# A change to a kernel

A Trainium2 kernel in raw Bass. Each change is traced through the code before it is run; then its result is given, and at the end why.

## The inputs

From the reference program:

~~~python
kernel_name = 'mk_adj_ffn_d1_adj_r2_12a894'
_drawn_inputs = setup_inputs
def setup_inputs(seed: int=0):
    np.random.seed(seed)
    _w = jnp.asarray
    def _rec_inputs():
        import jax
        import jax.numpy as jnp
        _gk = jax.random.key(seed)
        x = -0.0005207 + 1.001 * jax.random.normal(jax.random.fold_in(_gk, 1), (4096, 128), jnp.float32)
        _a = jax.random.bernoulli(jax.random.fold_in(_gk, 2), 0.00195312, (4096, 4096))
        _af = _a.astype(jnp.float32)
        adj = _af
        return (x, adj)
    x, adj = _rec_inputs()
    def _L0_gnn_setup():
        import jax, jax.numpy as jnp
        import numpy as np
        N, M, D = (4096, 4096, 128)
        GAMMA = 0.1
        NEG = -9000000000000000.0
        XAVIER_GAIN = 1.414
        key = jax.random.key(seed)
        k1, k2, k3, k4, k5 = jax.random.split(key, 5)
        input1 = jax.random.normal(k1, (N, D), dtype=jnp.float32)
        input2 = jax.random.normal(k2, (M, D), dtype=jnp.float32)
        adj = (jax.random.uniform(k3, (N, M)) < 0.004).astype(jnp.float32)
        std = XAVIER_GAIN * float(np.sqrt(2.0 / (D + 1)))
        a1 = jax.random.normal(k4, (D, 1), dtype=jnp.float32) * std
        a2 = jax.random.normal(k5, (D, 1), dtype=jnp.float32) * std
        return {'input1': input1, 'input2': input2, 'adj': adj, 'a1': a1, 'a2': a2}
    _L0_gnn_all = _L0_gnn_setup()
    _L0_gnn_in = {k: v for k, v in _L0_gnn_all.items() if k in ('input2', 'a1', 'a2')}
    del _L0_gnn_all
    def _L0_ffn_setup():
        import jax, jax.numpy as jnp
        import numpy as np
        IN_CH = 128
        OUT_CH = 128
        key = jax.random.key(seed)
        kx, kw, kb = jax.random.split(key, 3)
        x = jax.random.normal(kx, (8, 2048, IN_CH), dtype=jnp.float32)
        bound = 1.0 / np.sqrt(IN_CH)
        weight = jax.random.uniform(kw, (OUT_CH, IN_CH), dtype=jnp.float32, minval=-bound, maxval=bound)
        bias = jax.random.uniform(kb, (OUT_CH,), dtype=jnp.float32, minval=-bound, maxval=bound)
        return {'x': x, 'weight': weight, 'bias': bias}
    _L0_ffn_all = _L0_ffn_setup()
    _L0_ffn_in = {k: v for k, v in _L0_ffn_all.items() if k in ('weight', 'bias')}
    del _L0_ffn_all
    return {'x': x, 'adj': adj, 'L0_gnn_input2': _L0_gnn_in['input2'], 'L0_gnn_a1': _L0_gnn_in['a1'], 'L0_gnn_a2': _L0_gnn_in['a2'], 'L0_ffn_weight': _L0_ffn_in['weight'], 'L0_ffn_bias': _L0_ffn_in['bias']}
def setup_inputs(seed=0):
    import zlib
    import numpy as np
    out = dict(_drawn_inputs(seed))
    spreads = {}
    factors = {'L0_ffn_bias': 3.466}
    for name, (base, spread) in spreads.items():
        noise = np.random.default_rng([zlib.crc32(name.encode()), seed]).standard_normal(out[name].shape)
        drawn = base * np.exp(spread * noise) if base else spread * noise
        out[name] = jnp.asarray(drawn.astype(out[name].dtype))
    for name, factor in factors.items():
        out[name] = (out[name] * factor).astype(out[name].dtype)
    return out
~~~

## The kernel

This version passes the check below. Parts that the changes do not touch are left out, as marked.

~~~python
from contextlib import ExitStack
from math import log
import concourse.bass as bass
from concourse import mybir
ALU = mybir.AluOpType
ACT = mybir.ActivationFunctionType
AX = mybir.AxisListType
F32 = mybir.dt.float32
F16 = mybir.dt.float16
I32 = mybir.dt.int32
BF16 = mybir.dt.bfloat16
P = 128
N, M, D = 4096, 4096, 128
TILES = 2
CHUNK = TILES * P
CHUNKS = N // CHUNK
JT = M // P
QUARTERS = 4
QJ = JT // QUARTERS
RJ = 6
RJ0 = 4
WC = D + 1
EPS = 1e-5
SLOPE = 0.2
GAMMA = 0.1
WSCALE = 4096.0
LOSCALE = 2048.0
STEEP = -1e30
TINY = 1e-30
EPI = 7
PRE = 7
S2_RANGE = 17.0
RANGE_AT = CHUNKS - 2
IN2_LIMIT = 65000.0
IN2_FLOOR = 16.0
NEG = 9e15
GEN = 31
def gnn_ffn(nc, x, adj, in2, a1, a2, w_t, bias, s1_rows, out):
    with ExitStack() as ctx:
        def sb(name, shape, dt):
            return ctx.enter_context(nc.sbuf_tensor(name, shape, dt))
        def ps(name, shape, dt):
            return ctx.enter_context(nc.psum_tensor(name, shape, dt))
        def sem(name):
            return ctx.enter_context(nc.semaphore(name))
        stage = sb("stage", [P, QUARTERS, QJ * CHUNK], F32)
        adj_b = [sb(f"adj_b{b}", [P, JT, CHUNK], BF16) for b in range(2)]
# ... lines 48 to 51 left out
        w_y, w_u, w_v = [w[:, :].rearrange("p (t a b) -> p t a b", a=2, b=WC) for w in weights]
# ... lines 53 to 61 left out
        o_buf = [late[:, 3 + b, :] for b in range(2)]
# ... lines 63 to 69 left out
        ident = sb("ident", [P, P], F32)
# ... lines 71 to 82 left out
        x_pre = [sb(f"x_pre{b}", [P, TILES, D], F32) for b in range(2)]
# ... lines 84 to 89 left out
        pre_s1 = [sb(f"pre_s1_{b}", [P, TILES], F32) for b in range(2)]
# ... lines 91 to 93 left out
        s1_bc = [sb(f"s1_bc{b}", [P, CHUNK], F32) for b in range(2)]
# ... lines 95 to 108 left out
        acc_y = [ps(f"acc_y{t}", [P, 512], F32) for t in range(TILES)]
        acc_u = [ps(f"acc_u{t}", [P, 512], F32) for t in range(TILES)]
        acc_v = [ps(f"acc_v{t}", [P, 512], F32) for t in range(TILES)]
        turned = ps("turned", [P, 512], F32)
        small = ps("small", [P, 512], F32)
        xnt_ps = turned[:, 0:CHUNK]
        ffn_ps = small[:, 0:CHUNK]
        outside_ps = small[0:1, CHUNK:CHUNK + 1]
        def as_f32(buf):
            return buf[:, :, :].rearrange("p a b -> p (a b)").bitcast(F32).rearrange(
                "p (q r) -> p q r", q=2)
        halves = [as_f32(plus[0]), as_f32(plus[1])]
        gen_e = [halves[q // 2][:, q % 2, :] for q in range(QUARTERS)]
        halves_m = [as_f32(minus[0]), as_f32(minus[1])]
# ... lines 123 to 132 left out
        ffn_w_landed = sem("ffn_w_landed")
        adj_landed = [sem(f"adj_landed{q}") for q in range(QUARTERS)]
        xpre_landed = [sem(f"xpre_landed{b}") for b in range(2)]
        xres_landed = [sem(f"xres_landed{b}") for b in range(2)]
        out_stored = [sem(f"out_stored{b}") for b in range(2)]
        s1_stored = [sem(f"s1_stored{b}") for b in range(2)]
        s1_landed = [sem(f"s1_landed{b}") for b in range(2)]
        consts_ready = sem("consts_ready")
        ident_zeroed = sem("ident_zeroed")
        waits_apart = sem("waits_apart")
        range_step = sem("range_step")
        range_ops = sem("range_ops")
        outside_summed = sem("outside_summed")
# ... lines 146 to 173 left out
        pre_pool = sem("pre_pool")
        pre_scaled = sem("pre_scaled")
        ac_ready = sem("ac_ready")
        cast_done = sem("cast_done")
        steep_done = sem("steep_done")
        plus_ready = sem("plus_ready")
# ... lines 180 to 184 left out
        y_done = sem("y_done")
        lin_step = sem("lin_step")
        y_left = sem("y_left")
# ... lines 188 to 196 left out
        out_ready = sem("out_ready")
        def cols(tile):
            return slice(tile * P, (tile + 1) * P)
        def run_slots(eng, slot):
            for c in range(4):
                slot(c, c % 2)
            with eng.Fori(2, CHUNKS // 2 - 1) as pair:
                slot(2 * pair, 0)
                slot(2 * pair + 1, 1)
            slot(CHUNKS - 2, 0)
            slot(CHUNKS - 1, 1)
        def landed(n, b):
            return 16 * (n // 2 + 1) if isinstance(n, int) else 8 * (n - b) + 16
        def inner(c):
            return not isinstance(c, int) or c >= 1
        def ahead(c, k):
            return not isinstance(c, int) or c + k < CHUNKS
        def wait_apart(eng, signal, value):
            eng.wait_ge(signal, value)
            eng.sem_inc(waits_apart)
        def range_left(eng):
            eng.wait_ge(outside_ready, 1)
            return eng.value_load(outside[0:1, 0:1], min_val=0, max_val=P)
        block = ctx.enter_context(nc.Block())
        @block.sync
        def _(sp):
            def load_adj(n, q):
                sp.dma_start(stage[:, q, :], adj[n, q]).then_inc(adj_landed[q], 16)
            def store_s1(n, b):
                sp.wait_ge(pre_pool, PRE * n + 3)
                sp.dma_start(s1_rows[n].rearrange("(t p) -> p t", p=P), pre_s1[b][:, :],
                             allow_slow_non_contiguous=True).then_inc(s1_stored[b], 16)
            def spread_s1(n, b):
                sp.wait_ge(s1_stored[b], landed(n, b))
                if not isinstance(n, int) or n >= 2:
                    sp.wait_ge(steep_done, 4 * n - 4)
                    sp.wait_ge(plus_ready, 4 * n - 4)
                sp.dma_start(s1_bc[b][:, :], s1_rows[n].partition_broadcast(P)).then_inc(s1_landed[b], 16)
            sp.dma_start(a2_bc[:, :], a2.partition_broadcast(P)).then_inc(a2_landed, 16)
            sp.dma_start(in2_f[:, 0:QJ, :], in2[:, 0]).then_inc(in2_landed[0], 16)
            sp.dma_start(a1_bc[:, :], a1.partition_broadcast(P)).then_inc(a1_landed, 16)
            for b in range(2):
                sp.dma_start(x_pre[b][:, :, :], x[b]).then_inc(xpre_landed[b], 16)
            for q in range(1, QUARTERS):
                sp.dma_start(in2_f[:, q * QJ:(q + 1) * QJ, :], in2[:, q]).then_inc(in2_landed[q], 16)
            load_adj(0, 0)
            load_adj(0, 1)
            store_s1(0, 0)
            load_adj(0, 2)
            spread_s1(0, 0)
            load_adj(0, 3)
            sp.dma_start(x_res[0][:, :, :], x[0]).then_inc(xres_landed[0], 16)
            sp.dma_start(wt_sb[:, :], w_t).then_inc(ffn_w_landed, 16)
            sp.dma_start(bias_bc[:, :], bias.partition_broadcast(P)).then_inc(ffn_w_landed, 16)
            for q in range(QUARTERS):
                sp.wait_ge(cast_done, q + 1)
                load_adj(1, q)
                if q == 1:
                    store_s1(1, 1)
                if q == 2:
                    spread_s1(1, 1)
            def slot(c, b):
                if ahead(c, 2):
                    sp.wait_ge(pre_scaled, c + 1)
                    sp.dma_start(x_pre[b][:, :, :], x[c + 2]).then_inc(xpre_landed[b], 16)
                if ahead(c, 1):
                    if inner(c):
                        sp.wait_ge(y_left, 2 * c)
                    sp.dma_start(x_res[1 - b][:, :, :], x[c + 1]).then_inc(xres_landed[1 - b], 16)
                if ahead(c, 2):
                    for q in range(QUARTERS):
                        sp.wait_ge(cast_done, 4 * c + 5 + q)
                        load_adj(c + 2, q)
                        if q == 1:
                            store_s1(c + 2, b)
                        if q == 2:
                            spread_s1(c + 2, b)
                if inner(c):
                    sp.wait_ge(out_ready, c)
                    sp.dma_start(out[c - 1], o_buf[1 - b]).then_inc(out_stored[1 - b], 16)
            run_slots(sp, slot)
            last = (CHUNKS - 1) % 2
            sp.wait_ge(out_ready, CHUNKS)
            sp.dma_start(out[CHUNKS - 1], o_buf[last]).then_inc(out_stored[last], 16)
            count = range_left(sp)
            for b in range(2):
                sp.wait_ge(out_stored[b], 16 * CHUNKS // 2)
            with sp.If(count != 0):
                sp.dma_start(gen_in2[:, :, 0:D], in2.rearrange("p q j d -> p (q j) d")).then_inc(gen_weights, 16)
                with sp.Fori(0, CHUNKS) as n:
                    for q in range(QUARTERS):
                        sp.dma_start(stage[:, q, :], adj[n, q]).then_inc(gen_loaded, 16)
                    sp.dma_start(s1_bc[0][:, :], s1_rows[n].partition_broadcast(P)).then_inc(gen_loaded, 16)
                    sp.dma_start(x_res[0][:, :, :], x[n]).then_inc(gen_loaded, 16)
                    sp.wait_ge(gen_step, GEN * n + GEN)
                    sp.dma_start(out[n], o_buf[0]).then_inc(gen_stored, 16)
                    wait_apart(sp, gen_stored, 16 * n + 16)
        @block.gpsimd
        def _(pool):
            nc.gpsimd.memset(ident[:, :], 0.0).then_inc(ident_zeroed, 1)
            nc.gpsimd.memset(ones[:, :], 1.0)
            nc.gpsimd.memset(neg_half[:, :], -0.5)
# ... lines 299 to 301 left out
            def row_sums(n, b):
                wait_apart(pool, pre_moments, TILES * (n + 1))
                nc.gpsimd.tensor_scalar(pre_var[:, :], pre_mv[:, :, 1], EPS, None,
                                        ALU.add).then_inc(pre_pool, 1)
                pool.wait_ge(pre_pool, PRE * n + 1)
                nc.gpsimd.tensor_tensor(pre_rstd[b][:, :], pre_var[:, :], neg_half[:, :],
                                        ALU.pow).then_inc(pre_pool, 1)
                pool.wait_ge(pre_pool, PRE * n + 2)
                pool.wait_ge(pre_scaled, n + 1)
                if not isinstance(n, int) or n >= 2:
                    pool.wait_ge(ac_ready, n - 1)
                    pool.wait_ge(s1_stored[b], landed(n, b) - 16)
                nc.gpsimd.tensor_tensor(pre_s1[b][:, :], pre_dot[b][:, :], pre_rstd[b][:, :],
                                        ALU.mult).then_inc(pre_pool, 1)
            def factors(n, b, first):
                wait_apart(pool, pre_pool, PRE * n + 3)
                if first:
                    pool.wait_ge(g_ready, 1)
                nc.gpsimd.tensor_scalar(pre_h[:, :], pre_s1[b][:, :], g_col[:, 0:1], None,
                                        ALU.add).then_inc(pre_pool, 1)
                wait_apart(pool, pre_pool, PRE * n + 4)
                nc.gpsimd.tensor_scalar(ac_arg[b][:, 0, :], pre_h[:, :], 1.0 - SLOPE, 0.0,
                                        ALU.mult, ALU.min).then_inc(pre_pool, 1)
                nc.gpsimd.tensor_scalar(ac_arg[b][:, 2, :], pre_h[:, :], SLOPE - 1.0, 0.0,
                                        ALU.mult, ALU.min).then_inc(pre_pool, 1)
                wait_apart(pool, pre_pool, PRE * n + 6)
                nc.gpsimd.tensor_scalar(ac_arg[b][:, 1, :], ac_arg[b][:, 0, :], -log(LOSCALE), None,
                                        ALU.add).then_inc(pre_pool, 1)
            def post(n, b):
                wait_apart(pool, post_moments, TILES * (n + 1))
# ... lines 332 to 338 left out
                else:
                    pool.wait_ge(out_ready, n)
                for t in range(TILES):
                    last_add = nc.gpsimd.tensor_tensor(x1_bias[:, t, :], x1[b][:, t, :], bias_bc[:, :], ALU.add)
                last_add.then_inc(x1b_ready, 1)
            def low_y(q):
                qs = slice(q * QJ, (q + 1) * QJ)
                pool.wait_ge(in2_landed[q], 16)
                if q:
                    pool.wait_ge(wy_ready_pool, q)
                nc.gpsimd.tensor_scalar(val[2][:, :, 0:D], in2_f[:, qs, :], WSCALE, 1.0,
                                        ALU.mult, ALU.mult).then_inc(y_val, 1)
                pool.wait_ge(wy_high, q + 1)
                pool.wait_ge(y_val, q + 1)
                nc.gpsimd.tensor_tensor(w_y[:, qs, 1, 0:D], val[2][:, :, 0:D], w_y[:, qs, 0, 0:D],
                                        ALU.subtract).then_inc(wy_ready_pool, 1)
# ... lines 355 to 364 left out
            def low_v(q):
                qs = slice(q * QJ, (q + 1) * QJ)
                v = val_v[q % 2]
                pool.wait_ge(v_high, q + 1)
                nc.gpsimd.tensor_tensor(w_v[:, qs, 1, :], v, w_v[:, qs, 0, :], ALU.subtract).then_inc(v_low, 1)
# ... lines 370 to 386 left out
            low_v(QUARTERS - 1)
            def slot(c, b):
                if inner(c):
                    post(c - 1, 1 - b)
                if ahead(c, 2):
                    row_sums(c + 2, b)
                    factors(c + 2, b, False)
# ... lines 394 to 404 left out
        def _(act):
            def cast(n, q, b):
                act.wait_ge(adj_landed[q], 16 * (n + 1))
                if not isinstance(n, int) or n >= 2:
                    act.wait_ge(y_done, 2 * n - 2)
                    act.wait_ge(minus_ready, 4 * n - 4)
                nc.scalar.activation(adj_b[b][:, q * QJ:(q + 1) * QJ, :], stage[:, q, :], ACT.Copy)\
                    .then_inc(cast_done, 1)
            def sign_tests(n, q, b, tests=RJ):
                h = q % 2
                if q >= 2 or not isinstance(n, int) or n >= 1:
                    act.wait_ge(plus_ready, 4 * n + q - 1)
                for k in range(tests):
                    jt = (q + 1) * QJ - tests + k
                    ins = nc.scalar.activation(steep[:, h, k, :], s1_bc[b][:, :], ACT.Relu,
                                               bias=steep_s2[:, jt:jt + 1], scale=STEEP)
                ins.then_inc(steep_done, 1)
            def exps(n, b):
                act.wait_ge(pre_pool, PRE * (n + 1))
                if not isinstance(n, int) or n >= 2:
                    act.wait_ge(tile_left, 2 * n - 2)
                nc.scalar.activation(ac[b][:, :, :], ac_arg[b][:, :, :], ACT.Exp).then_inc(ac_ready, 1)
            def numerator(n, t, b):
                act.wait_ge(u_done, 2 * n + t + 1)
                act.wait_ge(ac_ready, n + 1)
                nc.scalar.activation(num[t][:, :], acc_u[t][:, 0:WC], ACT.Copy,
                                     scale=ac[b][:, 0, t:t + 1]).then_inc(num_ready, 1)
            def copy_turned(n):
                act.wait_ge(xn_turned, n + 1)
                if inner(n):
                    act.wait_ge(ffn_done, n)
                nc.scalar.activation(xn_t, xnt_ps, ACT.Copy).then_inc(xnt_ready, 1)
            for q in range(QUARTERS):
                act.wait_ge(in2_landed[q], 16)
                nc.scalar.activation(w_y[:, q * QJ:(q + 1) * QJ, 0, 0:D], in2_f[:, q * QJ:(q + 1) * QJ, :],
                                     ACT.Copy, scale=WSCALE).then_inc(wy_high, 1)
            cast(0, 0, 0)
            act.wait_ge(bd_arg_ready, 2)
            nc.scalar.activation(bd[:, :, :], bd_arg[:, :, :], ACT.Exp).then_inc(bd_ready, 1)
            cast(0, 1, 0)
            act.wait_ge(s2_signs, 2)
            def high_u(q):
                act.wait_ge(u_val, 2 * q + 2)
                nc.scalar.activation(w_u[:, q * QJ:(q + 1) * QJ, 0, :], val[q % 2], ACT.Copy,
                                     scale=1.0 / LOSCALE).then_inc(u_high, 1)
            def high_v(q):
                act.wait_ge(v_val, 2 * q + 2)
                nc.scalar.activation(w_v[:, q * QJ:(q + 1) * QJ, 0, :], val_v[q % 2], ACT.Copy).then_inc(v_high, 1)
            high_u(0)
            high_u(1)
            cast(0, 2, 0)
            high_v(0)
            high_u(2)
            act.wait_ge(s1_landed[0], 16)
            sign_tests(0, 0, 0, RJ0)
            cast(0, 3, 0)
            high_v(1)
            high_u(3)
            sign_tests(0, 1, 0, RJ0)
            cast(1, 0, 1)
            high_v(2)
            sign_tests(0, 2, 0, RJ0)
            cast(1, 1, 1)
            high_v(3)
            sign_tests(0, 3, 0, RJ0)
            exps(0, 0)
            cast(1, 2, 1)
            cast(1, 3, 1)
            def slot(c, b):
                def prepare(q):
                    if ahead(c, 1):
                        if q == 0:
                            act.wait_ge(s1_landed[1 - b], landed(c + 1, 1 - b))
                        if isinstance(c, int) and c == 1:
                            if q == 0:
                                cast(2, 0, 0)
                                cast(2, 1, 0)
                        elif inner(c):
                            cast(c + 1, q, 1 - b)
                        sign_tests(c + 1, q, 1 - b)
                order = ["first", "second", 0, 1, 2, 3] if isinstance(c, int) and c == 0 else \
                    [0, "cast", 1, "first", "second", 2, 3] if isinstance(c, int) and c == 1 else \
                    [0, 1, "first", 2, 3, "second"]
                for step in order:
                    if step == "cast":
                        cast(2, 2, 0)
                        cast(2, 3, 0)
                    elif step == "first":
                        numerator(c, 0, b)
                    elif step == "second":
                        numerator(c, 1, b)
                    else:
                        prepare(step)
                    if step == 2 and inner(c):
                        copy_turned(c - 1)
                    if step == 3 and ahead(c, 1):
                        exps(c + 1, 1 - b)
            run_slots(act, slot)
            copy_turned(CHUNKS - 1)
            with act.If(range_left(act) != 0):
                with act.Fori(0, CHUNKS) as n:
                    act.wait_ge(gen_step, GEN * n + 14)
                    for q in range(QUARTERS):
                        ins = nc.scalar.activation(gen_e[q], gen_e[q], ACT.Exp)
                    ins.then_inc(gen_step, 1)
        @block.tensor
        def _(pe):
            def turn(n):
                pe.wait_ge(xn_ready, n + 1)
                if inner(n):
                    pe.wait_ge(xnt_ready, n)
                for t in range(TILES):
                    ins = nc.tensor.transpose(xnt_ps[:, cols(t)], xn[:, t, :], ident[:, :])
                ins.then_inc(xn_turned, 1)
            def linear(n):
                pe.wait_ge(xnt_ready, n + 1)
                if inner(n):
                    pe.wait_ge(out_ready, n)
                if isinstance(n, int) and n == RANGE_AT:
                    pe.wait_ge(range_step, 5)
                    nc.tensor.matmul(outside_ps, range_col[:, 6:7], ones[:, 0:1],
                                     start=True, stop=True).then_inc(outside_summed, 1)
                for t in range(TILES):
                    ins = nc.tensor.matmul(ffn_ps[:, cols(t)], xn_t[:, cols(t)], wt_sb[:, :],
                                           start=True, stop=True)
                ins.then_inc(ffn_done, 1)
            def quarter(acc, left, right, t, q):
                for jt in range(q * QJ, (q + 1) * QJ):
                    ins = nc.tensor.matmul(acc[:, 0:2 * WC], left[:, jt, cols(t)],
                                           right[:, jt, :, :].rearrange("p a b -> p (a b)"),
                                           start=(jt == 0), stop=(jt == JT - 1))
                return ins
            def product(acc, left, right, t, ready, c):
                for q in range(QUARTERS):
                    if t == 0:
                        pe.wait_ge(ready, 4 * c + q + 1)
                    ins = quarter(acc, left, right, t, q)
                return ins
            pe.wait_ge(consts_ready, 1)
            pe.wait_ge(smax_ready, 1)
            nc.tensor.transpose(g_ps[0:1, :], s2_max[:, :], ident[:, :]).then_inc(smax_turned, 1)
            pe.wait_ge(top_ready, 1)
            nc.tensor.matmul(g_bc_ps, ones[0:1, :], top[0:1, :], start=True, stop=True).then_inc(top_spread, 1)
            def y_product(n, b):
                for t in range(TILES):
                    pe.wait_ge(y_left, 2 * n + t - 1)
                    product(acc_y[t], adj_b[b], w_y, t, cast_done, n).then_inc(y_done, 1)
            for q in range(QUARTERS):
                pe.wait_ge(cast_done, q + 1)
                if q < 2:
                    pe.wait_ge(wy_ready_pool, q + 1)
                else:
                    pe.wait_ge(wy_ready_dve, q - 1)
                for t in range(TILES):
                    ins = quarter(acc_y[t], adj_b[0], w_y, t, q)
                    if q == QUARTERS - 1:
                        ins.then_inc(y_done, 1)
            pe.wait_ge(g_ready, 1)
            for q in range(QUARTERS):
                pe.wait_ge(plus_ready, q + 1)
                pe.wait_ge(u_low, q + 1)
                for t in range(TILES):
                    ins = quarter(acc_u[t], plus[0], w_u, t, q)
                    if q == QUARTERS - 1:
# ... lines 569 to 575 left out
            def slot(c, b):
                if isinstance(c, int) and c == 1:
                    pe.wait_ge(tile_left, 2)
                    for q in range(QUARTERS):
                        pe.wait_ge(plus_ready, 4 + q + 1)
                        for t in range(TILES):
                            ins = quarter(acc_u[t], plus[1], w_u, t, q)
                            if q == QUARTERS - 1:
                                ins.then_inc(u_done, 1)
                        pe.wait_ge(minus_ready, 4 + q + 1)
                        for t in range(TILES):
                            ins = quarter(acc_v[t], minus[1], w_v, t, q)
                            if q == QUARTERS - 1:
                                ins.then_inc(tile_done, 1)
                    pe.wait_ge(ffn_w_landed, 32)
                    turn(0)
                elif inner(c):
                    for t in range(TILES):
                        pe.wait_ge(tile_left, 2 * c + t - 1)
                        product(acc_u[t], plus[b], w_u, t, plus_ready, c).then_inc(u_done, 1)
                        if t == 1 and isinstance(c, int) and c == 2:
                            turn(c - 1)
                        product(acc_v[t], minus[b], w_v, t, minus_ready, c).then_inc(tile_done, 1)
                        if t == 0 and not (isinstance(c, int) and c == 2):
                            turn(c - 1)
                    linear(c - 1)
                if ahead(c, 1):
                    y_product(c + 1, 1 - b)
                if isinstance(c, int) and c == 1:
                    linear(0)
            run_slots(pe, slot)
            turn(CHUNKS - 1)
            linear(CHUNKS - 1)
            with pe.If(range_left(pe) != 0):
                pe.wait_ge(gen_ones, 1)
                with pe.Fori(0, CHUNKS) as n:
# ... lines 612 to 616 left out
                    nc.tensor.matmul(small[:, 0:CHUNK], ones[:, :], late[:, 0, :],
                                     start=True, stop=True).then_inc(gen_step, 1)
                    pe.wait_ge(gen_step, GEN * n + 15)
                    for acc, left in ((acc_u, gen_e), (acc_y, [stage[:, q, :] for q in range(QUARTERS)])):
# ... lines 621 to 636 left out
        def _(dve):
            def pre_start(n, b):
                dve.wait_ge(xpre_landed[b], landed(n, b))
                if inner(n):
                    dve.wait_ge(pre_pool, PRE * n)
                for t in range(TILES):
                    nc.vector.bn_stats(pre_st[:, t, :], x_pre[b][:, t, :]).then_inc(pre_stats, 1)
                wait_apart(dve, pre_stats, TILES * (n + 1))
                for t in range(TILES):
                    nc.vector.bn_aggr(pre_mv[:, t, :], pre_st[:, t, :]).then_inc(pre_moments, 1)
                if not inner(n):
                    dve.wait_ge(a1_landed, 16)
                for t in range(TILES):
                    dve.wait_ge(pre_moments, TILES * n + t + 1)
                    ins = nc.vector.scalar_tensor_tensor(
                        out=junk[:, t, :], in0=x_pre[b][:, t, :], scalar=pre_mv[:, t, 0:1], in1=a1_bc[:, :],
                        op0=ALU.subtract, op1=ALU.mult, accum_out=pre_dot[b][:, t:t + 1])
                ins.then_inc(pre_scaled, 1)
            def compare(n, q, b, tests=RJ):
                dve.wait_ge(cast_done, 4 * n + q + 1)
                for jt in range(q * QJ, (q + 1) * QJ - tests):
                    nc.vector.scalar_tensor_tensor(out=plus[b][:, jt, :], in0=s1_bc[b][:, :],
                                                   scalar=neg_s2[:, jt:jt + 1], in1=adj_b[b][:, jt, :],
                                                   op0=ALU.is_gt, op1=ALU.mult)
            def combine(n, q, b, tests=RJ):
                lo, mid, hi = q * QJ, (q + 1) * QJ - tests, (q + 1) * QJ
                dve.wait_ge(steep_done, 4 * n + q + 1)
                nc.vector.tensor_tensor(plus[b][:, mid:hi, :], adj_b[b][:, mid:hi, :], steep[:, q % 2, 0:tests, :],
                                        ALU.is_gt).then_inc(plus_ready, 1)
                dve.wait_ge(plus_ready, 4 * n + q + 1)
                nc.vector.tensor_tensor(minus[b][:, lo:hi, :], adj_b[b][:, lo:hi, :], plus[b][:, lo:hi, :],
                                        ALU.subtract).then_inc(minus_ready, 1)
            def masks(n, q, b):
                compare(n, q, b)
                combine(n, q, b)
            def linear_part(n, t, b):
                g = 2 * n + t
                y_scale = (1.0 - GAMMA) / WSCALE
                if t == 0:
                    dve.wait_ge(xres_landed[b], landed(n, b))
                dve.wait_ge(y_done, g + 1)
                if inner(n):
                    dve.wait_ge(tile_left, g - 1)
                nc.vector.scalar_tensor_tensor(out=lin[t][:, :], in0=acc_y[t][:, 0:D], scalar=y_scale,
                                               in1=x_res[b][:, t, :], op0=ALU.mult,
                                               op1=ALU.add).then_inc(lin_step, 1)
                nc.vector.tensor_scalar(deg[t][:, :], acc_y[t][:, D:WC], GAMMA, None,
                                        ALU.mult).then_inc(lin_step, 1)
                dve.wait_ge(lin_step, 2 * g + 2)
                nc.vector.scalar_tensor_tensor(out=lin2[t][:, :], in0=acc_y[t][:, WC:WC + D], scalar=y_scale,
                                               in1=lin[t][:, :], op0=ALU.mult,
                                               op1=ALU.add).then_inc(y_left, 1)
            def epilogue(n, t, b):
                g = 2 * n + t
                def after(step):
                    dve.wait_ge(epi_step, EPI * g + step)
                dve.wait_ge(num_ready, g + 1)
                nc.vector.scalar_tensor_tensor(out=num2[t][:, :], in0=acc_u[t][:, WC:2 * WC],
# ... lines 695 to 718 left out
            def post_start(n):
                if inner(n):
                    wait_apart(dve, post_pool, 2 * n)
                wait_apart(dve, tile_left, 2 * n + 2)
                for t in range(TILES):
                    nc.vector.bn_aggr(post_mv[:, t, :], post_st[:, t, :]).then_inc(post_moments, 1)
            def post_end(n, b):
                dve.wait_ge(post_pool, 2 * n + 2)
                dve.wait_ge(post_moments, 2 * n + 2)
                if inner(n):
                    dve.wait_ge(xn_turned, n)
                for t in range(TILES):
                    ins = nc.vector.tensor_scalar(xn[:, t, :], x1[b][:, t, :], post_mv[:, t, 0:1],
                                                  post_rstd[:, t:t + 1], ALU.subtract, ALU.mult)
                ins.then_inc(xn_ready, 1)
            def finish(n, b):
                dve.wait_ge(ffn_done, n + 1)
                dve.wait_ge(x1b_ready, n + 1)
                if not isinstance(n, int) or n >= 2:
                    dve.wait_ge(out_stored[b], 16 * (n // 2) if isinstance(n, int) else 8 * (n - b))
                if isinstance(n, int) and n == RANGE_AT:
                    dve.wait_ge(outside_summed, 1)
                    nc.vector.tensor_copy(outside[:, :], outside_ps).then_inc(outside_ready, 1)
                nc.vector.tensor_tensor(o_buf[b], ffn_ps, late[:, 2, :],
                                        ALU.add).then_inc(out_ready, 1)
            def range_check(q):
                nc.vector.tensor_reduce(in2_top[:, q:q + 1], w_y[:, q * QJ:(q + 1) * QJ, 0, 0:D], AX.XY, ALU.max,
                                        apply_absolute_value=True).then_inc(range_step, 1)
                if q < QUARTERS - 1:
                    return
                nc.vector.tensor_scalar(range_col[:, 0:1], g_col[:, 0:1], S2_RANGE, None, ALU.subtract)
                nc.vector.tensor_reduce(range_col[:, 1:2], s2[:, :], AX.X, ALU.min).then_inc(range_ops, 1)
                dve.wait_ge(range_step, QUARTERS)
                nc.vector.tensor_reduce(range_col[:, 2:3], in2_top[:, :], AX.X, ALU.max).then_inc(range_ops, 1)
                dve.wait_ge(range_ops, 2)
                nc.vector.tensor_tensor(range_col[:, 3:4], range_col[:, 1:2], range_col[:, 0:1], ALU.is_ge)
                nc.vector.tensor_scalar(range_col[:, 4:5], range_col[:, 2:3], IN2_LIMIT, None, ALU.is_le)
                nc.vector.tensor_scalar(range_col[:, 5:6], range_col[:, 2:3], IN2_FLOOR, None,
                                        ALU.is_ge).then_inc(range_ops, 1)
                dve.wait_ge(range_ops, 3)
                nc.vector.tensor_tensor(range_col[:, 7:8], range_col[:, 3:4], range_col[:, 4:5],
                                        ALU.mult).then_inc(range_ops, 1)
                dve.wait_ge(range_ops, 4)
                nc.vector.tensor_tensor(range_col[:, 0:1], range_col[:, 7:8], range_col[:, 5:6],
                                        ALU.mult).then_inc(range_ops, 1)
                dve.wait_ge(range_ops, 5)
                nc.vector.tensor_scalar(range_col[:, 6:7], range_col[:, 0:1], 0.0, None,
                                        ALU.is_equal).then_inc(range_step, 1)
# ... lines 767 to 791 left out
            def low_y(q):
                qs = slice(q * QJ, (q + 1) * QJ)
                dve.wait_ge(wy_high, q + 1)
                nc.vector.scalar_tensor_tensor(out=w_y[:, qs, 1, 0:D], in0=in2_f[:, qs, :], scalar=WSCALE,
                                               in1=w_y[:, qs, 0, 0:D], op0=ALU.mult,
                                               op1=ALU.subtract).then_inc(wy_ready_dve, 1)
            def value_u(q):
                qs = slice(q * QJ, (q + 1) * QJ)
                if q >= 2:
                    dve.wait_ge(u_high, q - 1)
                    dve.wait_ge(u_low, q - 1)
                v = val[q % 2]
                nc.vector.scalar_tensor_tensor(
                    out=v[:, :, 0:D], in0=in2_f[:, qs, :], scalar=WSCALE * LOSCALE,
                    in1=bd[:, 0, qs].unsqueeze(2).to_broadcast([P, QJ, D]),
                    op0=ALU.mult, op1=ALU.mult).then_inc(u_val, 1)
                nc.vector.tensor_scalar(v[:, :, D], bd[:, 0, qs], WSCALE * LOSCALE, None,
                                        ALU.mult).then_inc(u_val, 1)
            def low_u(q):
                qs = slice(q * QJ, (q + 1) * QJ)
                dve.wait_ge(u_high, q + 1)
                dve.wait_ge(u_val, 2 * q + 2)
                nc.vector.scalar_tensor_tensor(out=w_u[:, qs, 1, :], in0=w_u[:, qs, 0, :], scalar=-LOSCALE,
                                               in1=val[q % 2], op0=ALU.mult, op1=ALU.add).then_inc(u_low, 1)
            low_y(2)
            dve.wait_ge(bd_ready, 1)
            value_u(0)
            value_u(1)
            pre_start(1, 1)
            dve.wait_ge(s1_landed[0], 16)
            dve.wait_ge(s2_signs, 2)
            low_u(0)
            value_u(2)
            low_y(3)
            low_u(1)
            compare(0, 0, 0, RJ0)
            combine(0, 0, 0, RJ0)
            value_u(3)
            low_u(2)
            compare(0, 1, 0, RJ0)
            combine(0, 1, 0, RJ0)
            low_u(3)
# ... lines 834 to 836 left out
            for t in range(TILES):
                linear_part(0, t, 0)
            def slot(c, b):
                if inner(c):
                    for t in range(TILES):
                        linear_part(c, t, b)
                    post_end(c - 1, 1 - b)
                if ahead(c, 2):
                    pre_start(c + 2, b)
                if isinstance(c, int) and c == CHUNKS - 1:
                    for q in range(QUARTERS):
                        range_check(q)
                if ahead(c, 1):
                    dve.wait_ge(s1_landed[1 - b], landed(c + 1, 1 - b))
                    if not inner(c):
                        dve.wait_ge(v_low, QUARTERS)
                order = ["compare", "first", "second", "combine", 1, 2, 3] if isinstance(c, int) and c == 0 else \
                    [0, 1, "first", 2, 3, "second"]
                for step in order:
                    if step == "first":
                        epilogue(c, 0, b)
                    elif step == "second":
                        epilogue(c, 1, b)
                    elif step == "compare":
                        compare(1, 0, 1)
                    elif step == "combine":
                        combine(1, 0, 1)
                    elif ahead(c, 1):
                        masks(c + 1, step, 1 - b)
                    if step == 3 and inner(c) and ahead(c, 1):
                        finish(c - 1, 1 - b)
                post_start(c)
                if not ahead(c, 1):
                    finish(c - 1, 1 - b)
            run_slots(dve, slot)
            last = CHUNKS - 1
            post_end(last, last % 2)
            finish(last, last % 2)
            with dve.If(range_left(dve) != 0):
                dve.wait_ge(gen_weights, 16)
                nc.vector.memset(gen_in2[:, :, D:WC], 1.0).then_inc(gen_ones, 1)
                with dve.Fori(0, CHUNKS) as n:
                    quarters = range(QUARTERS)
                    def after(step):
                        dve.wait_ge(gen_step, GEN * n + step)
                    dve.wait_ge(gen_loaded, 16 * 6 * n + 16 * 6)
                    for jt in range(JT):
# ... lines 884 to 911 left out
                    nc.vector.tensor_tensor(gen_max[:, 0:2 * CHUNK], gen_max[:, 0:2 * CHUNK],
                                            gen_max[:, 2 * CHUNK:4 * CHUNK], ALU.max).then_inc(gen_step, 1)
                    after(7)
                    nc.vector.tensor_tensor(gen_max[:, 0:CHUNK], gen_max[:, 0:CHUNK],
                                            gen_max[:, CHUNK:2 * CHUNK], ALU.max).then_inc(gen_step, 1)
                    after(9)
                    nc.vector.tensor_reduce(gen_mcol[:, :], turned[:, 0:CHUNK].rearrange("p (t j) -> p t j", j=P),
# ... lines 919 to 923 left out
                    after(12)
                    nc.vector.tensor_copy(s1_bc[1][:, :], small[:, 0:CHUNK]).then_inc(gen_step, 1)
                    after(13)
                    for q in quarters:
# ... lines 928 to 975 left out
def kernel(x, adj, L0_gnn_input2, L0_gnn_a1, L0_gnn_a2, L0_ffn_weight, L0_ffn_bias):
# ... lines 977 to 992 left out
    aps = [nc.dram_tensor(name, a.shape, F32, kind="ExternalInput").ap() for name, a in arrays.items()]
    s1_rows = nc.dram_tensor("s1_rows", (CHUNKS, CHUNK), F32, kind="Internal").ap()
    out = nc.dram_tensor("out", (CHUNKS, P, TILES * D), F32, kind="ExternalOutput").ap()
# ... lines 996 to 999 left out
~~~

## The check

Each version is built for the chip and then run in the instruction-level simulator with its race detector on. The run must end, and the outputs must be finite and agree with the reference within bounds. A version can fail by a data race, a semaphore race, a deadlock, NaN or inf, wrong values, a read of memory that it has not written, or a refusal by the build. The simulator fills memory that was never written with NaN and refuses most reads of bytes that still belong to an earlier tile.

## Change 1, to the kernel above

~~~diff
--- before.py
+++ after.py
@@ -113,6 +113,7 @@
         small = ps("small", [P, 512], F32)
         xnt_ps = turned[:, 0:CHUNK]
         ffn_ps = small[:, 0:CHUNK]
+        spread_ps = small[:, CHUNK:2 * CHUNK]
         outside_ps = small[0:1, CHUNK:CHUNK + 1]
         def as_f32(buf):
             return buf[:, :, :].rearrange("p a b -> p (a b)").bitcast(F32).rearrange(
@@ -136,7 +137,8 @@
         xres_landed = [sem(f"xres_landed{b}") for b in range(2)]
         out_stored = [sem(f"out_stored{b}") for b in range(2)]
         s1_stored = [sem(f"s1_stored{b}") for b in range(2)]
-        s1_landed = [sem(f"s1_landed{b}") for b in range(2)]
+        s1_spread = sem("s1_spread")
+        s1_ready = sem("s1_ready")
         consts_ready = sem("consts_ready")
         ident_zeroed = sem("ident_zeroed")
         waits_apart = sem("waits_apart")
@@ -223,15 +225,8 @@
             def load_adj(n, q):
                 sp.dma_start(stage[:, q, :], adj[n, q]).then_inc(adj_landed[q], 16)
             def store_s1(n, b):
-                sp.wait_ge(pre_pool, PRE * n + 3)
-                sp.dma_start(s1_rows[n].rearrange("(t p) -> p t", p=P), pre_s1[b][:, :],
-                             allow_slow_non_contiguous=True).then_inc(s1_stored[b], 16)
-            def spread_s1(n, b):
-                sp.wait_ge(s1_stored[b], landed(n, b))
-                if not isinstance(n, int) or n >= 2:
-                    sp.wait_ge(steep_done, 4 * n - 4)
-                    sp.wait_ge(plus_ready, 4 * n - 4)
-                sp.dma_start(s1_bc[b][:, :], s1_rows[n].partition_broadcast(P)).then_inc(s1_landed[b], 16)
+                sp.wait_ge(s1_ready, n + 1)
+                sp.dma_start(s1_rows[n:n + 1, :], s1_bc[b][0:1, :]).then_inc(s1_stored[b], 16)
             sp.dma_start(a2_bc[:, :], a2.partition_broadcast(P)).then_inc(a2_landed, 16)
             sp.dma_start(in2_f[:, 0:QJ, :], in2[:, 0]).then_inc(in2_landed[0], 16)
             sp.dma_start(a1_bc[:, :], a1.partition_broadcast(P)).then_inc(a1_landed, 16)
@@ -241,9 +236,7 @@
                 sp.dma_start(in2_f[:, q * QJ:(q + 1) * QJ, :], in2[:, q]).then_inc(in2_landed[q], 16)
             load_adj(0, 0)
             load_adj(0, 1)
-            store_s1(0, 0)
             load_adj(0, 2)
-            spread_s1(0, 0)
             load_adj(0, 3)
             sp.dma_start(x_res[0][:, :, :], x[0]).then_inc(xres_landed[0], 16)
             sp.dma_start(wt_sb[:, :], w_t).then_inc(ffn_w_landed, 16)
@@ -251,36 +244,38 @@
             for q in range(QUARTERS):
                 sp.wait_ge(cast_done, q + 1)
                 load_adj(1, q)
-                if q == 1:
-                    store_s1(1, 1)
-                if q == 2:
-                    spread_s1(1, 1)
-            def slot(c, b):
-                if ahead(c, 2):
-                    sp.wait_ge(pre_scaled, c + 1)
-                    sp.dma_start(x_pre[b][:, :, :], x[c + 2]).then_inc(xpre_landed[b], 16)
-                if ahead(c, 1):
-                    if inner(c):
+            sp.wait_ge(pre_scaled, 1)
+            sp.dma_start(x_pre[0][:, :, :], x[2]).then_inc(xpre_landed[0], 16)
+            store_s1(0, 0)
+            store_s1(1, 1)
+            for c in range(CHUNKS):
+                b = c % 2
+                if c + 3 < CHUNKS:
+                    sp.wait_ge(pre_scaled, c + 2)
+                    sp.dma_start(x_pre[1 - b][:, :, :], x[c + 3]).then_inc(xpre_landed[1 - b], 16)
+                if c + 1 < CHUNKS:
+                    if c:
                         sp.wait_ge(y_left, 2 * c)
                     sp.dma_start(x_res[1 - b][:, :, :], x[c + 1]).then_inc(xres_landed[1 - b], 16)
-                if ahead(c, 2):
+                if c + 2 < CHUNKS:
                     for q in range(QUARTERS):
                         sp.wait_ge(cast_done, 4 * c + 5 + q)
                         load_adj(c + 2, q)
-                        if q == 1:
-                            store_s1(c + 2, b)
-                        if q == 2:
-                            spread_s1(c + 2, b)
-                if inner(c):
-                    sp.wait_ge(out_ready, c)
-                    sp.dma_start(out[c - 1], o_buf[1 - b]).then_inc(out_stored[1 - b], 16)
-            run_slots(sp, slot)
+                if c >= 2:
+                    sp.wait_ge(out_ready, c - 1)
+                    sp.dma_start(out[c - 2], o_buf[b]).then_inc(out_stored[b], 16)
+                if c + 2 < CHUNKS:
+                    store_s1(c + 2, b)
+            sp.wait_ge(out_ready, CHUNKS - 1)
+            sp.dma_start(out[CHUNKS - 2], o_buf[CHUNKS % 2]).then_inc(out_stored[CHUNKS % 2], 16)
             last = (CHUNKS - 1) % 2
             sp.wait_ge(out_ready, CHUNKS)
             sp.dma_start(out[CHUNKS - 1], o_buf[last]).then_inc(out_stored[last], 16)
             count = range_left(sp)
             for b in range(2):
                 sp.wait_ge(out_stored[b], 16 * CHUNKS // 2)
+            for b in range(2):
+                sp.wait_ge(s1_stored[b], 16 * CHUNKS // 2)
             with sp.If(count != 0):
                 sp.dma_start(gen_in2[:, :, 0:D], in2.rearrange("p q j d -> p (q j) d")).then_inc(gen_weights, 16)
                 with sp.Fori(0, CHUNKS) as n:
@@ -310,7 +305,7 @@
                 pool.wait_ge(pre_scaled, n + 1)
                 if not isinstance(n, int) or n >= 2:
                     pool.wait_ge(ac_ready, n - 1)
-                    pool.wait_ge(s1_stored[b], landed(n, b) - 16)
+                    pool.wait_ge(s1_spread, n - 1)
                 nc.gpsimd.tensor_tensor(pre_s1[b][:, :], pre_dot[b][:, :], pre_rstd[b][:, :],
                                         ALU.mult).then_inc(pre_pool, 1)
             def factors(n, b, first):
@@ -429,6 +424,13 @@
                 act.wait_ge(ac_ready, n + 1)
                 nc.scalar.activation(num[t][:, :], acc_u[t][:, 0:WC], ACT.Copy,
                                      scale=ac[b][:, 0, t:t + 1]).then_inc(num_ready, 1)
+            def copy_spread(n, b):
+                act.wait_ge(s1_spread, n + 1)
+                if not isinstance(n, int) or n >= 2:
+                    act.wait_ge(steep_done, 4 * n - 4)
+                    act.wait_ge(plus_ready, 4 * n - 4)
+                    act.wait_ge(s1_stored[b], landed(n, b) - 16)
+                nc.scalar.activation(s1_bc[b][:, :], spread_ps, ACT.Copy).then_inc(s1_ready, 1)
             def copy_turned(n):
                 act.wait_ge(xn_turned, n + 1)
                 if inner(n):
@@ -442,6 +444,7 @@
             act.wait_ge(bd_arg_ready, 2)
             nc.scalar.activation(bd[:, :, :], bd_arg[:, :, :], ACT.Exp).then_inc(bd_ready, 1)
             cast(0, 1, 0)
+            copy_spread(0, 0)
             act.wait_ge(s2_signs, 2)
             def high_u(q):
                 act.wait_ge(u_val, 2 * q + 2)
@@ -455,7 +458,7 @@
             cast(0, 2, 0)
             high_v(0)
             high_u(2)
-            act.wait_ge(s1_landed[0], 16)
+            act.wait_ge(s1_ready, 1)
             sign_tests(0, 0, 0, RJ0)
             cast(0, 3, 0)
             high_v(1)
@@ -468,13 +471,14 @@
             high_v(3)
             sign_tests(0, 3, 0, RJ0)
             exps(0, 0)
+            copy_spread(1, 1)
             cast(1, 2, 1)
             cast(1, 3, 1)
             def slot(c, b):
                 def prepare(q):
                     if ahead(c, 1):
                         if q == 0:
-                            act.wait_ge(s1_landed[1 - b], landed(c + 1, 1 - b))
+                            act.wait_ge(s1_ready, c + 2)
                         if isinstance(c, int) and c == 1:
                             if q == 0:
                                 cast(2, 0, 0)
@@ -495,10 +499,12 @@
                         numerator(c, 1, b)
                     else:
                         prepare(step)
-                    if step == 2 and inner(c):
-                        copy_turned(c - 1)
                     if step == 3 and ahead(c, 1):
                         exps(c + 1, 1 - b)
+                if ahead(c, 2):
+                    copy_spread(c + 2, b)
+                if inner(c):
+                    copy_turned(c - 1)
             run_slots(act, slot)
             copy_turned(CHUNKS - 1)
             with act.If(range_left(act) != 0):
@@ -516,8 +522,19 @@
                 for t in range(TILES):
                     ins = nc.tensor.transpose(xnt_ps[:, cols(t)], xn[:, t, :], ident[:, :])
                 ins.then_inc(xn_turned, 1)
+            def spread(n, b):
+                pe.wait_ge(pre_pool, PRE * n + 3)
+                if not isinstance(n, int) or n >= 1:
+                    pe.wait_ge(s1_ready, n)
+                if not isinstance(n, int) or n >= 4:
+                    pe.wait_ge(out_ready, n - 3)
+                for t in range(TILES):
+                    ins = nc.tensor.matmul(spread_ps[:, cols(t)], pre_s1[b][:, t:t + 1].to_broadcast([P, P]),
+                                           ident[:, :], start=True, stop=True)
+                ins.then_inc(s1_spread, 1)
             def linear(n):
                 pe.wait_ge(xnt_ready, n + 1)
+                pe.wait_ge(s1_ready, n + 4 if not isinstance(n, int) else min(n + 4, CHUNKS))
                 if inner(n):
                     pe.wait_ge(out_ready, n)
                 if isinstance(n, int) and n == RANGE_AT:
@@ -545,10 +562,10 @@
             nc.tensor.transpose(g_ps[0:1, :], s2_max[:, :], ident[:, :]).then_inc(smax_turned, 1)
             pe.wait_ge(top_ready, 1)
             nc.tensor.matmul(g_bc_ps, ones[0:1, :], top[0:1, :], start=True, stop=True).then_inc(top_spread, 1)
-            def y_product(n, b):
-                for t in range(TILES):
-                    pe.wait_ge(y_left, 2 * n + t - 1)
-                    product(acc_y[t], adj_b[b], w_y, t, cast_done, n).then_inc(y_done, 1)
+            def y_product(n, t, b):
+                pe.wait_ge(y_left, 2 * n + t - 1)
+                product(acc_y[t], adj_b[b], w_y, t, cast_done, n).then_inc(y_done, 1)
+            spread(0, 0)
             for q in range(QUARTERS):
                 pe.wait_ge(cast_done, q + 1)
                 if q < 2:
@@ -559,6 +576,7 @@
                     ins = quarter(acc_y[t], adj_b[0], w_y, t, q)
                     if q == QUARTERS - 1:
                         ins.then_inc(y_done, 1)
+            spread(1, 1)
             pe.wait_ge(g_ready, 1)
             for q in range(QUARTERS):
                 pe.wait_ge(plus_ready, q + 1)
@@ -587,22 +605,26 @@
                             ins = quarter(acc_v[t], minus[1], w_v, t, q)
                             if q == QUARTERS - 1:
                                 ins.then_inc(tile_done, 1)
+                    spread(3, 1)
                     pe.wait_ge(ffn_w_landed, 32)
                     turn(0)
                 elif inner(c):
                     for t in range(TILES):
                         pe.wait_ge(tile_left, 2 * c + t - 1)
                         product(acc_u[t], plus[b], w_u, t, plus_ready, c).then_inc(u_done, 1)
-                        if t == 1 and isinstance(c, int) and c == 2:
+                        if t == 1:
+                            if ahead(c, 2):
+                                spread(c + 2, b)
                             turn(c - 1)
                         product(acc_v[t], minus[b], w_v, t, minus_ready, c).then_inc(tile_done, 1)
-                        if t == 0 and not (isinstance(c, int) and c == 2):
-                            turn(c - 1)
+                if ahead(c, 1):
+                    y_product(c + 1, 0, 1 - b)
+                if inner(c):
                     linear(c - 1)
                 if ahead(c, 1):
-                    y_product(c + 1, 1 - b)
-                if isinstance(c, int) and c == 1:
-                    linear(0)
+                    y_product(c + 1, 1, 1 - b)
+                if not inner(c):
+                    spread(2, 0)
             run_slots(pe, slot)
             turn(CHUNKS - 1)
             linear(CHUNKS - 1)
@@ -818,12 +840,12 @@
             value_u(0)
             value_u(1)
             pre_start(1, 1)
-            dve.wait_ge(s1_landed[0], 16)
             dve.wait_ge(s2_signs, 2)
             low_u(0)
             value_u(2)
             low_y(3)
             low_u(1)
+            dve.wait_ge(s1_ready, 1)
             compare(0, 0, 0, RJ0)
             combine(0, 0, 0, RJ0)
             value_u(3)
@@ -840,6 +862,8 @@
                 if inner(c):
                     for t in range(TILES):
                         linear_part(c, t, b)
+                    if not isinstance(c, int) or c >= 2:
+                        finish(c - 2, b)
                     post_end(c - 1, 1 - b)
                 if ahead(c, 2):
                     pre_start(c + 2, b)
@@ -847,7 +871,7 @@
                     for q in range(QUARTERS):
                         range_check(q)
                 if ahead(c, 1):
-                    dve.wait_ge(s1_landed[1 - b], landed(c + 1, 1 - b))
+                    dve.wait_ge(s1_ready, c + 2)
                     if not inner(c):
                         dve.wait_ge(v_low, QUARTERS)
                 order = ["compare", "first", "second", "combine", 1, 2, 3] if isinstance(c, int) and c == 0 else \
@@ -863,8 +887,6 @@
                         combine(1, 0, 1)
                     elif ahead(c, 1):
                         masks(c + 1, step, 1 - b)
-                    if step == 3 and inner(c) and ahead(c, 1):
-                        finish(c - 1, 1 - b)
                 post_start(c)
                 if not ahead(c, 1):
                     finish(c - 1, 1 - b)
~~~

### Trace

1. Hunks in order.
- `spread_ps = small[:, CHUNK:2 * CHUNK]`: columns 256..511 of bank `small`, shared with `ffn_ps` (0..255) and `outside_ps` (row 0, column 256).
- `s1_landed[2]` becomes `s1_spread` and `s1_ready`.
- SP: `store_s1` now writes DRAM from `s1_bc[b][0:1, :]`. `spread_s1` is removed, the loop is unrolled, x loads come one slot earlier, and out stores one later. A tail wait on `s1_stored` is added.
- Pool: `row_sums` waits `s1_spread`.
- ACT: `copy_spread` is new; `copy_turned` moves to slot end.
- PE: `spread` is new, `linear` gains a wait, `y_product` is split around `linear`, and `turn` moves.
- DVE: waits use `s1_ready`; `finish(c-2)` goes after `linear_part(c)`.

2. Values and operands. `spread` takes `pre_s1[b][:, t:t+1].to_broadcast([P, P])` as stationary and `ident` as moving operand. The Trainium skill's TensorE page gives lhsT.T @ rhs, so out[m, n] = sum over k of s1[k]·ident[k, n] = s1[n] in every row. Column t*128+p gets `pre_s1[p, t]`, the layout that `"(t p) -> p t"` gave. Both operands are fp32 in SBUF and each output is 128 columns in one bank. ACT then reads fp32 PSUM and writes SBUF, which is legal. `ident` is covered by `consts_ready` earlier on PE. Closed.

3. Bank `small`: can PE write one half while another engine reads the other? The PSUM page makes that an error even at disjoint columns.
- PE order is spread(0), spread(1), spread(2), spread(3), linear(0), spread(4), linear(1), ..., spread(15), linear(12), linear(13..15).
- spread(n), n≥4, waits `out_ready, n - 3`, so finish(n-4) is done. The last linear before spread(n) is linear(n-4). For n=4 that is finish(0), for n=9 finish(5), for n=15 finish(11).
- linear(n) waits `s1_ready` at n+4, so copy_spread(n+3) is done: linear(0) needs 4, linear(5) needs 9, linear(12) needs 16, and linear(13) is capped at 16.
- spread(n) waits `s1_ready, n`, so the previous copy is out before the rewrite.
- ACT copy_spread(n) lies between spread(n) and linear(n-3). DVE finish(n-4) is before spread(n) and finish(n-3) after linear(n-3), so the two readers never meet.
- `outside_ps` is written in linear(14), behind `s1_ready` 16; linear(15) waits `out_ready` 15, after the DVE read.
- `start=True` clears bits over the whole bank, but every group here is a single matmul, so nothing is lost.

4. Is `small` also the bank of `g_ps` or `g_bc_ps`? Their definitions are left out, and spread(0,0) precedes `pe.wait_ge(g_ready, 1)`. That wait stands directly before the first writes of `acc_u`, while the first `acc_y` writes lack it. It fits g tiles placed in the acc_u/acc_v banks, but does not prove it. No printed line shows a clash; some doubt stays.

5. `s1_bc` hazards. copy_spread(n), n≥2, waits `steep_done` 4n-4 (ACT tests of n-2), `plus_ready` 4n-4 (DVE compares of n-2) and `s1_stored[b]` at landed-16. For n=2: 4, 4, 16, the last being store 0. For n=4: 12, 12, 32, being stores 0 and 2. For n=15, b=1: 56, 56, 112, seven stores. Store n waits `s1_ready` n+1, so a later store's increments cannot fill an earlier count.
Readers: DVE waits `s1_ready` 1 before compare(0,0), then c+2 per slot; ACT does likewise. Pool overwrites `pre_s1[b]` only after `s1_spread, n - 1`, when spread(n-2) is done. Closed.

6. Prologue deadlock? ACT reaches copy_spread(0,0) after cast(0,1). It needs spread(0) on PE, hence `pre_pool` 3 and the g transposes. In the old code SP put store_s1(0), with the same wait on 3, before load_adj(0,2), so row_sums(0) could not depend on cast(0,2) or anything after it on ACT. high_u(0) and high_u(1) now follow copy_spread; their `u_high` is waited for by DVE value_u(2) and low_u. The printed DVE order runs pre_start(1) before low_u(0), so pre_start(0) lies earlier still. Pool's printed blocks wait on `v_high`, not `u_high`; value_v is partly left out. No cycle appears.
copy_spread(1) sits before cast(1,2), which formerly depended on `pre_pool` 10 through SP. PE spread(1) needs the y(0) quarters: casts of chunk 0 and `wy_ready_dve` 2, the latter set by DVE low_y(3), which is before the new wait on `s1_ready`. All those come earlier. Closed.

7. Slots 0 and 1. PE slot 0 ends with spread(2): `pre_pool` 17 comes from DVE pre_start(2) and Pool slot 0. x[2] was loaded after `pre_scaled` 1. ACT's copy_spread(2) then needs 4, 4, 16, all supplied.
PE slot 1: the U and V quarters, then spread(3) with `pre_pool` 24 and `s1_ready` 3. x[3] is loaded in SP trip 0 after `pre_scaled` 2. Next come turn(0), y(2,0) with `y_left` 3, and linear(0). linear(0) needs `xnt_ready` 1 from ACT's slot-1 end, after copy_spread(3). ACT's path to that end needs DVE masks(2), which need neither linear(0) nor y(2,1). Closed.

8. Middle trip c=6. DVE: linear_part(6) needs y(6) from PE slot 5. finish(4) needs linear(4), PE slot 5, and post(4), Pool slot 5. Then post_end(5) and pre_start(8) follow; pre_start(8) uses x[8], loaded in SP trip 5.
Pool post(5) waits `out_ready` 5, now supplied by finish(4) earlier in this slot, so x1_bias is not overwritten early. PE spread(8) needs row_sums(8), `s1_ready` 8 and `out_ready` 5; turn(5) needs post_end(5). V(6,1) follows, releasing epilogue(6,1).
Of PE's work, ACT's numerator(6,1) needs only U(6,1), issued before spread. copy_spread(8) and copy_turned(5) come last; y(7,0) needs casts of chunk 7 from this ACT slot and `y_left` 13. linear(5), then y(7,1), complete the trip. The printed waits point backwards without a ring.

9. SP loop and tail. Trip c loads x[c+3] after `pre_scaled` c+2, when chunk c+1, the buffer's last tenant, is consumed. x_res waits `y_left` 2c; adj waits cast(c+1,q), all reachable before store_s1(c+2). out[c-2] uses `o_buf[b]` after `out_ready` c-1, matching finish(c-2, b).
finish(13) waits `out_stored[1]` 96, so out[11] is stored. finish(14) needs 112 on b=0, stores 0 to 12, the last in SP trip 14; finish(15) needs out[13] from trip 15. Tail stores 14 and 15 bring each to 128. The `s1_stored` waits of 128 match eight stores each, before the general path reads `s1_rows`.
range_check runs in DVE slot 15 after finish(13) and before finish(14), so linear(14) gets `range_step` 5.

10. Forecast. The riskiest new access is `spread_ps` in the bank of `ffn_ps`; `out_ready, n - 3` and the `s1_ready` wait in `linear` close it both ways. The prologue turns up no ring. Left open are the unseen bank of `g_ps` and `g_bc_ps` and the hidden parts of epilogue, post and value_v. No printed line leads to a failure, so a pass is expected.

Verdict before the run: it passes the check (chance of passing: 81 in 100).

### Result

The version passed the check. It also gave the right result on a Trainium2 chip.

## Why change 1 passed

A near version failed with a semaphore race:

~~~text
SemaphoreRace: The program ends on core 0 but no engine of the core is ordered after these semaphore increments. Wait for each on core 0 before the program ends (a plain Pool drain also waits for Pool's own DMAs):
  semaphore $117 s1_stored0: SP (I-283) (incremented it to 128)
  semaphore $118 s1_stored1: SP (I-297) (incremented it to 128)
~~~

From that version to this one:

~~~diff
--- before.py
+++ after.py
@@ -275,7 +275,7 @@
             for b in range(2):
                 sp.wait_ge(out_stored[b], 16 * CHUNKS // 2)
+            for b in range(2):
+                sp.wait_ge(s1_stored[b], 16 * CHUNKS // 2)
             with sp.If(count != 0):
-                for b in range(2):
-                    sp.wait_ge(s1_stored[b], 16 * CHUNKS // 2)
                 sp.dma_start(gen_in2[:, :, 0:D], in2.rearrange("p q j d -> p (q j) d")).then_inc(gen_weights, 16)
                 with sp.Fori(0, CHUNKS) as n:
~~~

The change made the `s1_rows` stores a side product. Formerly `spread_s1` waited `s1_stored[b]` at `landed(n, b)` for every chunk, up to 16 * 8 = 128, so each store was waited for before its row was read back. Now `s1_bc` is filled from PSUM, and `copy_spread(n, b)` waits only `landed(n, b) - 16`: at most 112, for n = 14 and n = 15. The last store on each semaphore has no other waiter on the ordinary path.

The line that keeps it right is SP's `sp.wait_ge(s1_stored[b], 16 * CHUNKS // 2)`, standing before `with sp.If(count != 0):`. In the near version the same two waits stood inside that `If`. The message names exactly the two increments to 128, by SP I-283 and I-297, with no engine ordered after them at program end; likely these are the stores of chunks 14 and 15. The rule, that some engine must be ordered after these DMA stores' increments before the program ends, comes from the message; that a wait inside the `If` does not meet it is what the diff shows.

The bank shared by `spread_ps` and `ffn_ps` also holds: `out_ready, n - 3` and `s1_ready, n` in `spread` and `s1_ready` at n + 4, capped at 16, in `linear` keep the ACT and DVE reads apart from the PE writes and from each other.

The trace in hindsight. The forecast was right. Step 3 decided the bank question, and step 9 counted the 128 waits, but justified them only by the general path's read of `s1_rows`; that they must also run when the general path is skipped was not said. Step 9 also says "finish(14) needs 112 on b=0, stores 0 to 12": recounted, `16 * (n // 2)` gives 112, seven stores on b=0, outputs 0, 2, ..., 12, so it stands. Step 4 rested on the unseen banks of `g_ps` and `g_bc_ps`, and step 6 partly on left-out DVE and Pool lines; the pass settles for the simulator that neither breaks, and the chip run gave the right result.

To carry over. When a DMA store loses the reader that waited for it each trip, recount the largest value any engine waits for on its semaphore, and check that the final increment is waited for outside every conditional block that can be skipped when the store has run.
